# A change to a kernel

A Trainium2 kernel in Tile. Each change is traced through the code before it is run; then its result is given, and at the end why.

## The inputs

From the reference program:

~~~python
kernel_name = 'mk_conv_seq_d2_conv_nchw128_68a323'
~~~

The reference program's inputs, by name, type and shape:

~~~text
x: float32 [4, 128, 128, 128]
L0_conv_ln1_g: float32 [128]
L0_conv_ln1_b: float32 [128]
L0_conv_w_qkv: float32 [128, 384]
L0_conv_w_out: float32 [128, 128]
L0_conv_b_out: float32 [128]
L0_conv_ln2_g: float32 [128]
L0_conv_ln2_b: float32 [128]
L0_conv_w_p0: float32 [128, 256]
L0_conv_b_p0: float32 [256]
L0_conv_dw_k: float32 [256, 1, 5, 5]
L0_conv_bn_g: float32 [256]
L0_conv_bn_b: float32 [256]
L0_conv_w_p2: float32 [256, 128]
L0_conv_b_p2: float32 [128]
L1_conv_w1: float32 [128, 128, 3, 3]
L1_conv_w2: float32 [128, 128, 3, 3]
L1_conv_gamma1: float32 [128]
L1_conv_beta1: float32 [128]
L1_conv_gamma2: float32 [128]
L1_conv_beta2: float32 [128]
~~~

## The kernel

This version passes the check below. Parts that the changes do not touch are left out, as marked.

~~~python
from contextlib import ExitStack, nullcontext
import concourse.bass as bass
import concourse.tile as tile
from concourse import bass_isa, mybir
from concourse.masks import make_identity
from concourse._compat import with_exitstack
F32 = mybir.dt.float32
F8 = mybir.dt.float8e4
AF = mybir.ActivationFunctionType
ALU = mybir.AluOpType
AX = mybir.AxisListType
P = 128
HEADS = 4
HD = P // HEADS
RS = 16
STEP = RS - 2
NR = (P - RS) // STEP + 1
NT = RS * RS
RB = 4
LB = 8
NBLK = P // RB
NU2 = NBLK // 2
QW = P + 2
LN_EPS = 1e-5
BN_EPS = 1e-5
ROUND = 12582912.0
N_TAPS = 25
MAX_SCORE = 64.0
GR = 8
# ... lines 30 to 39 stand in the diff
@with_exitstack
def layers(
    ctx: ExitStack,
    tc: tile.TileContext,
    safe: bool,
    flag: bass.AP,
    x: bass.AP,
    ln1_g: bass.AP,
    ln1_b: bass.AP,
    w_qkv: bass.AP,
    w_out: bass.AP,
    b_out: bass.AP,
    ln2_g: bass.AP,
    ln2_b: bass.AP,
    w_p0: bass.AP,
    b_p0: bass.AP,
    dw_k: bass.AP,
    bn_g: bass.AP,
    bn_b: bass.AP,
    w_p2: bass.AP,
    b_p2: bass.AP,
    w1: bass.AP,
    w2: bass.AP,
    gamma1: bass.AP,
    beta1: bass.AP,
    gamma2: bass.AP,
    beta2: bass.AP,
    out: bass.AP,
):
    nc = tc.nc
    B = x.shape[0]
    PSUM = bass.MemoryType.PSUM
    tag = "s" if safe else "f"
    const = ctx.enter_context(tc.tile_pool(name=f"const_{tag}", bufs=1))
    dram = ctx.enter_context(
# ... lines 75 to 85 stand in the diff
    def vector(v, name):
        n = v.shape[0] // P
        t = vectors[:, used[0] : used[0] + n]
        used[0] += n
        nc.sync.dma_start(out=t, in_=v.rearrange("(h p) -> p h", p=P))
        return t
    nc.scalar.preload_act_table_set("natural_log_exp_and_others")
# ... lines 93 to 102 left out
    g1, b1 = vector(ln1_g, "g1"), vector(ln1_b, "b1")
# ... lines 104 to 106 left out
    g2, b2 = vector(ln2_g, "g2"), vector(ln2_b, "b2")
    wp0 = const.tile([P, 2, P], F32, name="wp0")
    nc.sync.dma_start(out=wp0, in_=w_p0.rearrange("p (h m) -> p h m", h=2))
    bp0 = vector(b_p0, "bp0")
    with (
        tc.tile_pool(name=f"prep_{tag}", bufs=1) as prep,
        tc.tile_pool(name=f"ps_p_{tag}", bufs=1, space=PSUM) as ps_p,
    ):
        center = prep.tile([P, P], F32, name="center")
        nc.vector.tensor_scalar(center, ident, -1.0 / P, None, ALU.add)
# ... lines 117 to 119 left out
        nc.tensor.matmul(pb[:, 0:1], wqkv[:, :P], b1, start=True, stop=True)
        nc.vector.tensor_copy(qb, pb[:, 0:1])
        bv = prep.tile([P, 1], F32, name="bv")
        nc.tensor.matmul(pb[:, 1:2], wqkv[:, 2 * P :], b1, start=True, stop=True)
        nc.vector.tensor_copy(bv, pb[:, 1:2])
        nc.tensor.matmul(pb[:, 2:3], wo, bv, start=True, stop=True)
        nc.vector.tensor_tensor(bo, pb[:, 2:3], bo, ALU.add)
        for h in range(2):
            nc.tensor.matmul(pb[:, 3 + h : 4 + h], wp0[:, h, :], b2, start=True, stop=True)
        nc.vector.tensor_tensor(bp0, pb[:, 3:5], bp0, ALU.add)
        nc.vector.tensor_scalar(wqkv, wqkv, g1, None, ALU.mult)
        nc.vector.tensor_scalar(wp0, wp0, g2, None, ALU.mult)
        for w in (wqkv, wp0.rearrange("p h m -> p (h m)")):
            n = w.shape[1]
            pw = ps_p.tile([P, 3 * P], F32, name="pw")
            nc.tensor.matmul(pw[:, :n], center, w, start=True, stop=True)
            nc.vector.tensor_copy(w, pw[:, :n])
    quad = const.tile([P, HEADS], F32, name="quad")
    nc.vector.tensor_reduce(quad, ident.rearrange("p (q d) -> p q d", d=32), AX.X, ALU.add)
    bands = [(b, i) for b in range(B) for i in range(NR)]
    units = [(b, 0, NG) for b in range(B - 1)] + [(B - 1, g, n) for g, n in ((0, 8), (8, 4), (12, 4))]
    sctx = ctx.enter_context(ExitStack())
# ... lines 142 to 151 stand in the diff
        )
        rp, op = pool("rp", 2), pool("op", 2)
        y2p = pool("y2p", 1)
        work, dev, xnp, xfp = pool("work", 1), pool("dev", 2), pool("xnp", 3), pool("xfp", 2)
        rowp = pool("rowp", 4, space=bass.MemoryType.DRAM)
        small = pool("small", 6)
        ps_s, ps_o, ps_m = (pool(n, k, space=PSUM) for n, k in (("ps_s", 1), ("ps_o", 1), ("ps_m", 3)))
# ... lines 159 to 247 stand in the diff
            ks = const.tile([P, 1], F32, name=f"kscale{n}")
            wq.append(q)
            kscale.append(ks)
            held = {}
            def load():
                held["w"] = scratch(9 * P)
                nc.sync.dma_start(out=held["w"], in_=w)
            def largest():
# ... lines 256 to 258 left out
                store(row[0:1, :P].rearrange("a p -> p a"), am)
            def spread():
                row = held["row"]
                held["am"] = dev.tile([P, 256], F32, name="rstd")[:, :P]
                nc.sync.dma_start(out=held["am"], in_=bass.AP(row.tensor, row.offset, [[0, P], [1, P]]))
            def scales():
                alpha = held["alpha"] = small.tile([P, 1], F32, name="alpha", bufs=2)
                nc.vector.tensor_reduce(alpha, held["am"], AX.X, ALU.max)
                nc.vector.tensor_scalar(alpha, alpha, 1e-12, None, ALU.add)
# ... lines 268 to 274 left out
            def to_int():
                nc.vector.tensor_scalar(held["w"], held["w"], ROUND, None, ALU.add)
# ... lines 277 to 283 left out
            return [load, largest, spread, clip_all, widen, to_int, to_f8]
# ... lines 285 to 291 left out
        def normalise(src, n, sel=None):
# ... lines 293 to 298 left out
                ps = ps_m.tile([P, 2, 256], F32, name="pm")
# ... lines 300 to 337 left out
            def scaled():
                xn = held.pop("xn")
                halves = [xn[:, hh * n // 2 : (hh + 1) * n // 2] for hh in range(2)]
                for hh, t in enumerate(halves):
                    by = held["all"][hh].rearrange("p q w -> p (q w)") if sel is not None else t
# ... lines 343 to 345 left out
        def store(out, in_):
            stores.append((out, in_))
        def flush(n, engine=nc.sync):
            for out, in_ in stores[:n]:
                engine.dma_start(out=out, in_=in_)
            del stores[:n]
# ... lines 352 to 385 left out
        def ln1_chunks(t, sel=None):
            chunks = []
            for at, (r, n) in enumerate(row_blocks(t)):
# ... lines 389 to 400 left out
                def project(m, hh, r=r, n=n // 2, held=held):
                    r = r + hh * n
                    pm = ps_m.tile([P, 512], F32, name="pm")
# ... lines 404 to 415 left out
        def post_begin(t):
            b, i = bands[t]
            rows = RS if i == NR - 1 else STEP
# ... lines 419 to 428 left out
        def post_chunks(t, sel=None):
            b, i = bands[t]
            chunks = []
            for at, (r, n) in enumerate(finished(t)):
# ... lines 433 to 436 left out
                def project(hh, r=r, n=n, at=at, held=held):
                    if hh == 0:
                        held["xf"] = xfp.tile([P, LB * P], F32, name="xf")
                    px = slice(hh * n // 2 * P, (hh + 1) * n // 2 * P)
                    pm = ps_m.tile([P, 512], F32, name="pm")
                    po = pm[:, : n // 2 * P]
                    product(po, wo, rows_of(ob[t], r + hh * n // 2, n // 2))
                    nc.vector.scalar_tensor_tensor(
                        held["xf"][:, px], po, bo, xr[t, at][:, px], ALU.add, ALU.add
                    )
                    if hh:
                        row = i * STEP + r
                        cut = min(n, GR - row % GR)
                        for a, z in ((0, cut), (cut, n)):
                            if z > a:
                                g, ro = divmod(row + a, GR)
                                store(
                                    xf_d[b].rearrange("p (h o g c) -> p h o g c", h=2, o=GR, c=P)[
                                        :, g // 8, ro : ro + z - a, g % 8, :
                                    ],
                                    held["xf"][:, a * P : z * P].rearrange("p (r c) -> p r c", c=P),
                                )
                def second(held=held, scaled=scaled):
                    held["xn"] = scaled()
                def p0(h, hh, r=r, n=n // 2, held=held):
                    row = i * STEP + r + hh * n
                    pm = ps_m.tile([P, 512], F32, name="pm")
# ... lines 464 to 586 stand in the diff
            def late(k):
                if k < early:
                    load(k, 2, 2, 0)
                    load(k, 1, 3, 1)
# ... lines 591 to 629 stand in the diff
            S = {}
            def begin():
                ob[t] = op.tile([P, RS, P], F32, name="ob")
            def queries(j, hs, r=0, n=RS):
                return qs[t][hs, r : r + n, j * STEP : j * STEP + RS]
            def region(src, j):
                return src[t][:, j].rearrange("p r c -> p (r c)")
            def values_in(j):
                two = range(j, min(j + 2, NR))
                pv = ps_m.tile([P, 2, 2, P], F32, name="pm")
                for m in range(len(two)):
# ... lines 641 to 645 left out
                nc.scalar.copy(v[:, : len(two)], pv[:, : len(two)])
                for m in range(len(two)):
                    S["v", j + m] = v[:, m]
            def scores(j):
                sc = [ps_s.tile([P, 2, 2, NT], F32, name=f"sc{p}") for p in range(2)]
                for kc in range(2):
                    for h in range(HEADS):
                        hs = slice(h * HD, (h + 1) * HD)
                        nc.tensor.matmul(
                            sc[h // 2][:, h % 2, kc, :].rearrange("p (r c) -> p r c", c=RS),
                            region(kr, j)[hs, kc * P : (kc + 1) * P], queries(j, hs),
# ... lines 657 to 659 left out
                for p in range(2):
                    pt = att.tile([P, 2, 2, NT], F32, name="pt")
                    nc.scalar.activation(pt, sc[p], AF.Exp)
                    S["pt", j].append(pt)
            def halves(j):
                S["sm", j] = []
                for p in range(2):
                    sm = sums.tile([P, 2, NT], F32, name=f"sm{p}")
                    pt = S["pt", j][p]
                    add = nc.vector.tensor_tensor if p else nc.gpsimd.tensor_tensor
                    add(sm, pt[:, :, 0, :], pt[:, :, 1, :], ALU.add)
                    S["sm", j].append(sm)
            def scores_safe(j):
# ... lines 673 to 677 left out
                for h in range(HEADS):
                    hs = slice(h * HD, (h + 1) * HD)
                    sc = ps_s.tile([P, 2, 2, NT], F32, name=f"sc{h % 2}")
# ... lines 681 to 706 left out
            def values(j):
                pt, v = S.pop(("pt", j)), S.pop(("v", j))
                po = ps_o.tile([P, 2, NT], F32, name="po")
                for kc in range(2):
                    for h in range(HEADS):
                        hs = slice(h * HD, (h + 1) * HD)
# ... lines 713 to 716 left out
                if not safe:
                    sm = S.pop(("sm", j))
                    for h in range(HEADS):
                        hs = slice(h * HD, (h + 1) * HD)
# ... lines 721 to 730 left out
                else:
                    rd = sums.tile([P, NT], F32, name="rd")
                    nc.vector.reciprocal(rd, po[:, 1, :])
# ... lines 734 to 737 left out
                if j:
                    seam = o[:, :, j * STEP : j * STEP + 2]
                    nc.gpsimd.tensor_tensor(seam, seam, part, ALU.add)
# ... lines 741 to 744 left out
        def beside(t, sel=None):
            one = list(early) if t else ln1_chunks(1)
            early[:] = ln1_chunks(t + 2) if t + 2 < T else []
            two = post_chunks(t - 1, sel) if t else []
            had = len(todo)
            if t >= 2:
                b, i = bands[t - 2]
                if i == NR - 1 and b < B - 1:
                    todo.extend(conv_steps(b))
                    share[0] = NR if b < B - 2 else 5
                elif b == B - 1 and i == 4:
                    todo.extend(conv_steps(B - 1))
                    share[0] = 2
                elif b == B - 1 and i == 6:
                    todo.extend(conv_steps(B))
                    share[0] = 1
            fresh = len(todo) > had
            n = len(todo) // share[0] if fresh else -(-len(todo) // max(share[0], 1))
            conv = [todo.pop(0) for _ in range(n)]
            share[0] -= 1
            a1, a2 = one if one else ([None] * 9,) * 2
            b1, b2 = two if two else ([None] * 11,) * 2
            if t == T:
                return [
                    *conv, *left, *b1[:2], *b2[:2], b1[2], b1[3], b2[2], b2[3], b1[4], b2[4], b1[5], b2[5],
                    b1[6], *b1[7:], b2[6], *b2[7:],
                ]
# ... lines 772 to 778 stand in the diff
            x2 = lambda: fetch(t, 1)
# ... lines 780 to 801 stand in the diff
                if s:
                    n = len(stores)
# ... lines 804 to 810 stand in the diff
            todo += one[n : n + 1] + two[max(n - 1, 0) : n]
        todo += band_matrices()
        share[0] = NR + 1
        for blk in row_blocks(0):
            xb[0, blk[0]] = load_rows(xp, "xt", 0, *blk)
        bng, bnb = vector(bn_g, "bng"), vector(bn_b, "bnb")
# ... lines 817 to 821 left out
        with nullcontext() if safe else tc.manual_schedule(engines=MANUAL):
            ln1_begin(0)
            sel = selector(scratch(4 * P))
            for steps in zip(*ln1_chunks(0, sel)):
                run(steps)
            last = None
            for t in range(T):
                flush(len(stores))
                scores, halves, values_in, values = attention(t)
                if t + 1 < T:
# ... lines 832 to 837 stand in the diff
                    halves(j)
                    if j == 0 and t:
                        post_begin(t - 1)
                    run(side[1])
                    if j % 2 == 0:
                        values_in(j)
# ... lines 844 to 847 left out
            assert not todo
            flush(len(stores))
            post_begin(T - 1)
            bctx.close()
            pools = [actx.enter_context(tc.tile_pool(name=f"late{n}_{tag}", bufs=n)) for n in (1, 2)]
            run(left)
            left.clear()
            flush(len(stores))
            rest = conv_rest(len(units) - 1, pools[0], pools[0], pools[1])
            run(beside(T, selector(pools[0].tile([P, 4 * P], F32, name="sel"))))
            flush(len(stores))
            rest()
    def affine(mean, var, n, gamma, beta, name):
        rs = const.tile([P, n], F32, name=f"rs{name}")
        nc.vector.tensor_scalar(rs, var, BN_EPS, None, ALU.add)
# ... lines 863 to 869 left out
    def batchnorm(st, gamma, beta, ks, times, name):
# ... lines 871 to 874 left out
        at = B * NBLK - 8
# ... lines 876 to 880 left out
        def most():
            nc.vector.bn_aggr(mv, st[:, :at, :].rearrange("p c s -> p (c s)"))
            half = at * RB * P / 2.0
# ... lines 884 to 902 left out
    with (
        nullcontext() if safe else tc.manual_schedule(engines=MANUAL),
        tc.tile_pool(name=f"bn0_{tag}", bufs=1) as bn0,
        tc.tile_pool(name=f"ps_q_{tag}", bufs=1, space=PSUM) as ps_q,
    ):
        nk = NCK * 2 * 4
# ... lines 909 to 936 left out
    if not safe:
        with (
            tc.tile_pool(name="prep2", bufs=1) as prep,
            tc.tile_pool(name="ps_p2", bufs=1, space=PSUM) as ps_p,
# ... lines 941 to 969 left out
    st1 = const.tile([P, B * NBLK, 6], F32, name="st1")
    st2 = const.tile([P, B * NBLK, 6], F32, name="st2")
# ... lines 972 to 979 left out
    U = 2 * RB * P
    units = [(b, h * GR + (k - 1) % GR) for b in range(B) for h in range(2) for k in range(GR)]
    conv_units = [(b, k) for b in range(B) for k in range(2 * GR)]
# ... lines 983 to 989 left out
    def conv3x3(pool, n, w):
        b, k = conv_units[n]
        pc = pool.tile([P, 2, RB, P], F32, name="pc")
        for h in range(2):
            for t in range(9):
                dy, dx = divmod(t, 3)
                r = first_row(k % GR + dy - 1) + k // GR * 8 + h * RB
                nc.tensor.matmul(
                    pc[:, h], w[:, t, :], q1[b][:, r : r + RB, dx : dx + P],
                    start=(t == 0), stop=(t == 8),
                )
        return pc.rearrange("p h r c -> p h (r c)")
    def stats_of(st, n, pc):
        for h in range(2):
            nc.vector.bn_stats(st[:, 2 * n + h, :], pc[:, h])
# ... lines 1005 to 1012 left out
    def gelu_stage():
        with (
            tc.tile_pool(name="ld", bufs=3) as ld,
            tc.tile_pool(name="bw", bufs=2) as bw,
            tc.tile_pool(name="ps_b", bufs=2, space=PSUM) as ps_b,
            tc.tile_pool(name="ps_c", bufs=2, space=PSUM) as ps_c,
        ):
            loaded, stores = {}, []
            def load(n):
                b, k = units[n]
                cv = ld.tile([P, 2, U], F32, name="cv")
                nc.sync.dma_start(
                    out=cv,
                    in_=cv_d[b][k // GR].rearrange("(h p) m g x -> p h (m g x)", p=P)[:, :, pixels(k % GR)],
                )
                loaded[n] = [cv]
# ... lines 1029 to 1033 left out
            def gelus(n):
                for px in (slice(0, U // 2), slice(U // 2, U)) if n == 0 else (slice(0, U),):
                    cv = loaded[n][0][:, :, px]
                    for h in range(2):
                        nc.scalar.activation(
                            cv[:, h], cv[:, h], AF.Gelu, bias=sh0[:, h : h + 1], scale=sc0[:, h : h + 1]
                        )
                    nc.scalar.activation(cv, cv, AF.Gelu)
            def second_projection(n):
                b, k = units[n]
                cv, xf = loaded.pop(n)
                pb = ps_b.tile([P, 2, RB * P], F32, name="pb")
                for m in range(2):
                    px = slice(m * RB * P, (m + 1) * RB * P)
                    for h in range(2):
                        nc.tensor.matmul(
                            pb[:, m], wp2[:, h, :], cv[:, h, px], start=(h == 0), stop=(h == 1)
                        )
                y = bw.tile([P, U], F32, name="y")
                by_phase = lambda t, e: t.rearrange("p (n e) -> p e n", e=NC)[:, 2 * e : 2 * e + 2]
                for e in range(2):
                    nc.vector.scalar_tensor_tensor(
                        by_phase(y, e), pb[:, e].rearrange("p (e n) -> p e n", e=2), bp2, by_phase(xf, e),
                        ALU.add, ALU.add,
                    )
                a = bw.tile([P, U], F32, name="a")
                nc.gpsimd.tensor_scalar(a, y, 1.0, 0.0, ALU.min, ALU.max)
                stores.append((id_d[b][:, pixels(k)], y))
                return a
            def quantise(n, a):
                b, k = units[n]
                nc.vector.tensor_scalar(a, a, 15.0, ROUND, ALU.mult, ALU.add)
                to_int(rows_in(q1[b], k), a)
            def keep(n, pc):
                b, k = conv_units[n]
                c = c1_s[:, pixels(k)] if b == B - 1 else bw.tile([P, U], F32, name="c1")
                nc.scalar.copy(c, pc.rearrange("p h n -> p (h n)"))
                if b < B - 1:
                    stores.append((c1_d[b][:, pixels(k)], c))
            for n in range(2):
                load(n)
            for n in range(2):
                load_xf(n)
# ... lines 1077 to 1083 stand in the diff
                while stores:
                    out_, in_ = stores.pop(0)
                    nc.sync.dma_start(out=out_, in_=in_)
# ... lines 1087 to 1099 stand in the diff
                nc.sync.dma_start(out=out_, in_=in_)
    def last_stages():
        with (
            tc.tile_pool(name="fp", bufs=3) as fp,
            tc.tile_pool(name="zp", bufs=4) as zp,
            tc.tile_pool(name="idp", bufs=8) as idp,
            tc.tile_pool(name="ps_d", bufs=4, space=PSUM) as ps_d,
        ):
            firsts, idt = {}, {}
            order = [
                m for k in range(NU2)
                for m in (*range((B - 1) * k, (B - 1) * (k + 1)), (B - 1) * NU2 + k)
            ]
            def load_first(n):
                b, k = units[n]
                if b == B - 1:
                    firsts[n] = c1_s[:, pixels(k)]
                else:
                    firsts[n] = fp.tile([P, U], F32, name="c1l")
                    nc.sync.dma_start(out=firsts[n], in_=c1_d[b][:, pixels(k)])
            def load_id(at):
                b, k = conv_units[order[at]]
                idt[at] = idp.tile([P, U], F32, name="idt")
                nc.sync.dma_start(out=idt[at], in_=id_d[b][:, pixels(k)])
# ... lines 1124 to 1130 stand in the diff
                    load_id(n // 4)
                if n < len(units):
                    a = firsts.pop(n)
                    parts = (slice(0, RB), slice(RB, 2 * RB)) if n == 0 else (slice(0, 2 * RB),)
# ... lines 1135 to 1144 stand in the diff
                    b, k = units[n]
                    for h in parts:
                        px = slice(h.start * P, h.stop * P)
                        nc.vector.tensor_scalar(a[:, px], a[:, px], 15.0, ROUND, ALU.min, ALU.add)
                        to_int(rows_in(q1[b], k)[:, h], a[:, px])
                if n == len(units) - 1:
                    most2()
            sc2, sh2 = rest2()
            stores = []
            for at, n in enumerate(order):
                b, k = conv_units[n]
                pc = conv3x3(ps_d, n, wq[1]).rearrange("p h n -> p (h n)") if b < B - 1 else c1_s[:, pixels(k)]
                z = zp.tile([P, U], F32, name="z")
                nc.scalar.activation(z, pc, AF.Identity, bias=sh2, scale=sc2)
                nc.vector.tensor_tensor(z, z, idt.pop(at), ALU.add)
                if at + 8 < len(order):
                    load_id(at + 8)
                nc.sync.dma_start(
                    out=out[b, :, k // GR * 64 + k % GR : k // GR * 64 + 64 : GR, :],
# ... lines 1164 to 1168 left out
def conv_seq_kernel(tc: tile.TileContext, *args: bass.AP):
    nc = tc.nc
    with tc.tile_pool(name="flag", bufs=1) as fp:
# ... lines 1172 to 1182 left out
def kernel(**inputs):
# ... lines 1184 to 1190 left out
    for name in _INS:
# ... lines 1192 to 1197 left out
        args.append(nc.dram_tensor(f"in_{name}_dram", a.shape, _mybir.dt.from_np(a.dtype), kind="ExternalInput").ap())
    args.append(nc.dram_tensor("out_0_dram", tuple(inputs["x"].shape), _mybir.dt.float32, kind="ExternalOutput").ap())
# ... lines 1200 to 1203 left out
~~~

## The check

Each version is built for the chip and then run in the instruction-level simulator with its race detector on. The run must end, and the outputs must be finite and agree with the reference within bounds. A version can fail by a data race, a semaphore race, a deadlock, NaN or inf, wrong values, a read of memory that it has not written, or a refusal by the build. The simulator fills memory that was never written with NaN and refuses most reads of bytes that still belong to an earlier tile. Tile gives a tile its slot at its first write; tiles of one tag take their slots in the order in which the code first writes them, while other ready work may be reordered; a deadlock over slots is found when the kernel is built.

## Change 1, to the kernel above

~~~diff
--- before.py
+++ after.py
@@ -30,10 +30,10 @@
 NG = P // GR
 NC = 4
 CW = P // NC
-CX = CW + 1
-KD = NC * (GR + 4)
+IW = P // 2
+KD = 2 * (GR + 4)
+NS = 16
 NCK = 8
-LAG = 4
 MANUAL = {mybir.EngineType.PE, mybir.EngineType.Activation, mybir.EngineType.DVE, mybir.EngineType.SP}
 def row_chunks(start, stop, n=RB):
     return [(r, min(n, stop - r)) for r in range(start, stop, n)]
@@ -75,11 +75,11 @@
         tc.tile_pool(name=f"dram_{tag}", bufs=1, space=bass.MemoryType.DRAM)
     )
     xf_d = [dram.tile([P, P * P], F32, name=f"xf_d{b}") for b in range(B)]
-    y2_d = [dram.tile([NC * GR, 2 * P, NG + 1, CX], F32, name=f"y2_d{b}") for b in range(B)]
+    y2_d = [dram.tile([2 * GR, 2 * P, NG + 1, IW], F32, name=f"y2_d{b}") for b in range(B)]
     cv_d = [dram.tile([2, 2 * P, 32, NG // 2, CW], F32, name=f"cv_d{b}") for b in range(B)]
-    dw_d = dram.tile([2 * NCK, KD, 2, 16 * 32], F32, name="dw_d")
-    pad_d = dram.tile([2 * GR + 3, 2 * NC + 3, 2 * P], F32, name="pad_d")
-    band_d = dram.tile([32, 2, KD, 2 * P], F32, name="band_d")
+    dw_d = dram.tile([NS, 4, 32, 4, 4 * 32], F32, name="dw_d")
+    pad_d = dram.tile([3 * GR - 1, 11, 2 * P], F32, name="pad_d")
+    band_d = dram.tile([32, 4, 32, 2 * P], F32, name="band_d")
     c1_d = [dram.tile([P, P * P], F32, name=f"c1_d{b}") for b in range(B - 1)]
     id_d = [dram.tile([P, P * P], F32, name=f"id_d{b}") for b in range(B)]
     vectors, used = const.tile([P, 24], F32, name="vectors"), [0]
@@ -142,10 +142,9 @@
     stp = sctx.enter_context(tc.tile_pool(name=f"st0_{tag}", bufs=1))
     st0 = stp.tile([P, NCK, 2, 4, len(units), 6], F32, name="st0")
     mvp = stp.tile([P, 2, NCK * 2 * 4], F32, name="mvp")
-    def chunk_stats(k):
-        flat = st0[:, k].rearrange("p a j n s -> p (a j) (n s)")
-        for m in range(8):
-            nc.vector.bn_aggr(mvp[:, :, 8 * k + m], flat[:, m, :])
+    def channel_stats(at):
+        flat = st0.rearrange("p k a j n s -> p (k a j) (n s)")
+        nc.vector.bn_aggr(mvp[:, :, at], flat[:, at, :])
     with ExitStack() as actx:
         pool = lambda name, bufs, **k: actx.enter_context(
             tc.tile_pool(name=f"{name}_{tag}", bufs=bufs, **k)
@@ -159,89 +158,87 @@
         bctx = actx.enter_context(ExitStack())
         pool = lambda name, bufs: bctx.enter_context(tc.tile_pool(name=f"{name}_{tag}", bufs=bufs))
         xp, yp, sums = pool("xp", 2), pool("yp", 2), pool("sums", 1)
-        up, cp = pool("up", 3), pool("cp", 2)
+        up, wp, cp = pool("up", 3), pool("wp", 4), pool("cp", 4)
         att, attn_t, attn_v = pool("att", 2 if safe else 4), pool("attn_t", 2), pool("attn_v", 2)
-        y2t = [[y2p.tile([P, RB, NC * CX], F32, name=f"y2_{h}{n}") for n in range(2)] for h in range(2)]
-        for t in (*y2t[0], *y2t[1]):
-            nc.gpsimd.memset(t, 0.0)
+        y2t = [[y2p.tile([P, RB, 2, IW], F32, name=f"y2_{h}{n}") for n in range(2)] for h in range(2)]
         stores = []
         xb, xr, yr, qs, kr, ob = {}, {}, {}, {}, {}, {}
         def scratch(n):
-            return up.tile([P, 4 * (NG + 1) * CX], F32, name="u")[:, :n]
+            return up.tile([P, 2 * NG * IW], F32, name="u")[:, :n]
         def band_matrices():
             held = {}
             def zeros():
-                zero = scratch(48 * CX)
+                zero = scratch(24 * IW)
                 nc.gpsimd.memset(zero, 0.0)
                 held["taps"] = taps = scratch(2 * P)[:N_TAPS]
                 nc.sync.dma_start(out=taps, in_=dw_k.rearrange("c o i j -> (o i j) c"))
-                n = (2 * GR + 3) * (2 * NC + 3) * 2 * P // P
+                n = (3 * GR - 1) * 11 * 2 * P // P
                 nc.sync.dma_start(
                     out=pad_d.rearrange("y x c -> (y x c)").rearrange("(p n) -> p n", p=P),
                     in_=zero[:, :n],
                 )
                 held["zero"] = zero
             def edges(b):
-                step = (NG + 1) * CX
-                for m, n, g in ((0, 2 * NC, 0), (2 * NC, 6 * NC, NG)):
+                step = (NG + 1) * IW
+                for m, n, g in ((0, 4, 0), (4, 2 * GR - 4, NG)):
                     n = 2 * n
                     nc.sync.dma_start(
                         out=bass.AP(
-                            y2_d[b].tensor, y2_d[b][m, 0, g, 0:1].offset, [[n * step, P], [step, n], [1, CX]]
+                            y2_d[b].tensor, y2_d[b][m, 0, g, 0:1].offset, [[n * step, P], [step, n], [1, IW]]
                         ),
-                        in_=held["zero"][:, : n * CX].rearrange("p (n x) -> p n x", x=CX),
+                        in_=held["zero"][:, : n * IW].rearrange("p (n x) -> p n x", x=IW),
                     )
             def padded_taps():
                 for dy in range(5):
                     nc.sync.dma_start(
-                        out=pad_d[GR - 1 + dy, NC - 1 : NC + 4, :],
+                        out=pad_d[GR - 1 + dy, 3:8, :],
                         in_=held["taps"][5 * dy : 5 * dy + 5, :],
                     )
-            def by_outputs(ro, a):
+            def by_outputs(ro):
                 for eo in range(NC):
                     nc.sync.dma_start(
-                        out=band_d[NC * ro + eo].rearrange("s (r a e) c -> a s r (e c)", a=2, e=2)[a],
+                        out=band_d[NC * ro + eo].rearrange("s (r e) c -> s r (e c)", e=2),
                         in_=bass.AP(
                             pad_d.tensor,
-                            pad_d[GR - 1 - ro, NC - 1 + 2 * (1 - a) - eo, 0:1].offset,
-                            [[NC * 2 * P, 2], [(2 * NC + 3) * 2 * P, GR + 4], [1, 4 * P]],
+                            pad_d[GR - 1 - ro, 3 - eo, 0:1].offset,
+                            [[2 * 2 * P, 4], [11 * 2 * P, 16], [1, 4 * P]],
                         ),
                     )
-            def load(c, s):
-                by_m = scratch(32 * 64)[:KD].rearrange("p (m c) -> p m c", m=32)
+            def load(i):
+                held[i] = by_m = scratch(32 * 64).rearrange("p (m c) -> p m c", m=32)
                 nc.sync.dma_start(
-                    out=by_m, in_=band_d[:, s, :, c : c + 64].rearrange("m p c -> p m c")
-                )
-                held[c, s] = by_m
-            def turn(c, s, half):
+                    out=by_m,
+                    in_=band_d[:, :, :, 64 * i : 64 * i + 64].rearrange("m s p c -> (s p) m c"),
+                )
+            def turn(i, half):
                 if half == 0:
-                    held["c"] = scratch(32 * 64)[:KD]
-                by_m, by_c = held[c, s], held["c"]
+                    held["c"] = scratch(32 * 64)
+                by_m, by_c = held[i], held["c"]
                 nc.vector.tensor_copy(
                     by_c[:, half * 1024 : half * 1024 + 1024].rearrange("p (c m) -> p m c", m=32),
                     by_m[:, :, 32 * half : 32 * half + 32],
                 )
                 if half:
-                    del held[c, s]
-                    nc.sync.dma_start(
-                        out=dw_d[c // 16 : (c + 64) // 16, :, s, :].rearrange("k p n -> p k n"),
-                        in_=by_c.rearrange("p (k n) -> p k n", n=16 * 32),
-                    )
+                    del held[i]
+                    for sh in range(4):
+                        nc.sync.dma_start(
+                            out=dw_d[:, i, :, sh, :].rearrange("k p n -> p k n"),
+                            in_=by_c[32 * sh : 32 * sh + 32].rearrange("p (k n) -> p k n", k=NS),
+                        )
             def several(*steps):
                 def run_all():
                     for s in steps:
                         s()
                 return run_all
             each = lambda f, args: [lambda a=a: f(*a) for a in args]
-            pieces = [(c, s) for c in range(0, 2 * P, 64) for s in range(2)]
             steps = [zeros, *each(edges, [(b,) for b in range(B)]), padded_taps, lambda: None]
-            steps += each(by_outputs, [(ro, a) for ro in range(GR) for a in range(2)])
-            steps += [lambda: None, lambda: load(*pieces[0])]
-            for n, p in enumerate(pieces):
+            steps += each(by_outputs, [(ro,) for ro in range(GR)])
+            steps += [lambda: None, lambda: load(0)]
+            for i in range(4):
                 steps.append(
-                    several(lambda p=p: turn(*p, 0), *each(load, pieces[n + 1 : n + 2]))
-                )
-                steps.append(lambda p=p: turn(*p, 1))
+                    several(lambda i=i: turn(i, 0), *each(load, [(i + 1,)] if i < 3 else []))
+                )
+                steps.append(lambda i=i: turn(i, 1))
             return steps
         def quantised(n, w):
             q = const.tile([P, 9, P], F8, name=f"wq{n}")
@@ -464,123 +461,125 @@
                     product(pm[:, : n * P], wp0[:, h, :], held["xn"][hh])
                     y = y2t[h].pop(0)
                     y2t[h].append(y)
-                    to = y[:, :n].rearrange("p r (a f x) -> p r a f x", a=2, x=CX)
-                    by = pm[:, : n * P].rearrange("p (r x a f) -> p r a f x", r=n, a=2, f=2)
                     nc.scalar.activation(
-                        to[:, :, 0, :, :CW], by[:, :, 0], AF.Identity, bias=bp0[:, h : h + 1]
-                    )
-                    nc.vector.tensor_scalar(
-                        to[:, :, 1, :, 1:], by[:, :, 1], bp0[:, h : h + 1], None, ALU.add
+                        y[:, :n],
+                        pm[:, : n * P].rearrange("p (r c e) -> p r e c", r=n, e=2),
+                        AF.Identity, bias=bp0[:, h : h + 1],
                     )
                     cut = min(n, GR - (row + 2) % GR)
                     for a, z in ((0, cut), (cut, n)):
                         if z > a:
                             g, r0 = divmod(row + 2 + a, GR)
                             store(
-                                y2_d[b][NC * r0 : NC * (r0 + z - a), h * P : (h + 1) * P, g, :].rearrange(
-                                    "q p x -> p q x"
+                                y2_d[b][2 * r0 : 2 * (r0 + z - a), h * P : (h + 1) * P, g, :].rearrange(
+                                    "m p x -> p m x"
                                 ),
-                                y[:, a:z].rearrange("p r (q x) -> p (r q) x", x=CX),
+                                y[:, a:z].rearrange("p r e x -> p (r e) x"),
                             )
                 chunks.append(
                     [lambda p=project: p(0), lambda p=project: p(1), squares, variance, deviation, spread, second]
                     + [lambda p=p0, h=h, hh=hh: p(h, hh) for hh in range(2) for h in range(2)]
                 )
             return chunks
-        def weights(wt, k, jj, n, dma):
-            for half in range(2):
-                dma(
-                    out=wt[64 * half : 64 * half + KD].rearrange("p s c m -> p s (c m)"),
-                    in_=dw_d[2 * k + half, :, :, 256 * jj : 256 * (jj + n)],
-                )
-        def depthwise(outs, wt, ut, n):
-            for j in range(n // 4):
-                for s in range(2):
-                    for half in range(2):
-                        hs = slice(64 * half, 64 * half + KD)
-                        for q in range(4):
-                            c = 4 * j + q
-                            nc.tensor.matmul(
-                                outs[half][32 * q : 32 * q + 32, j],
-                                wt[hs, s, c, :], ut[hs, c, : outs[half].shape[2], s : s + CW],
-                                start=(s == 0), stop=(s == 1),
-                            )
+        def depthwise(outs, wt, ut):
+            for s, (a, z) in ((1, (0, CW)), (0, (1, CW)), (3, (0, CW - 1)), (2, (0, CW))):
+                for i in range(4):
+                    hs = slice(32 * i, 32 * i + KD)
+                    for q in range(4):
+                        nc.tensor.matmul(
+                            outs[i][32 * q : 32 * q + 32, :, a:z],
+                            wt[hs, s, q, :], ut(q)[hs, :, 2 * a + s - 1 : 2 * z + s - 2 : 2],
+                            start=(s == 1), stop=(s == 2),
+                        )
         def fetch_input(ut, b, g, ch, below):
             n, ng = ut.shape[1:3]
-            rows = 4 if below else GR
-            for half in range(2):
-                to = ut[64 * half + NC * GR * below : 64 * half + NC * (GR * below + rows)]
-                src = y2_d[b][0 : NC * rows, ch + 16 * half : ch + 16 * half + n]
-                if ng > NG:
-                    m = (n * ng - below) * CX
+            m = 8 if below else 2 * GR
+            for i in range(4):
+                at = 32 * i + 2 * GR * below
+                c = 64 * i + ch
+                nc.sync.dma_start(
+                    out=ut[at : at + m].rearrange("p c g x -> p c (g x)"),
+                    in_=y2_d[b][:m, c : c + n, g + below : g + below + ng].rearrange("p c g x -> p c (g x)"),
+                )
+        def results(b, g, ng, i, k):
+            gh = -(-ng // 8)
+            return bass.AP(
+                cv_d[b].tensor,
+                cv_d[b][g // 8, 64 * i + 4 * k, 0, g % 8, 0:1].offset,
+                [[8 * CW, P], [2 * P * 32 * 8 * CW, gh], [1, ng // gh * CW]],
+            )
+        def stat(i, k, n):
+            return st0.rearrange("p k a j n s -> p (k a j) n s")[:, NS * i + k, n, :]
+        def conv_steps(n):
+            b, g0, ng = units[n]
+            nk = max(1, 8 // ng)
+            nu = max(1, ng // 8)
+            ahead = {16: 1, 8: 3, 4: 2}[ng]
+            steps, U, W = [], {}, {}
+            def load(at):
+                k = nk * at
+                W[at] = []
+                for m in range(nk):
+                    wt = wp.tile([P, 4, 4, 32], F32, name="w")
                     nc.sync.dma_start(
-                        out=to.rearrange("p c g x -> p (c g x)")[:, :m],
-                        in_=bass.AP(src.tensor, src.offset + below * CX, [src.ap[0], [1, m]]),
+                        out=wt.rearrange("p s c m -> p (s c m)"), in_=dw_d[k + m].rearrange("i p s n -> (i p) (s n)")
                     )
-                else:
-                    nc.sync.dma_start(
-                        out=to.rearrange("p c g x -> p c (g x)"),
-                        in_=src[:, :, g + below : g + below + ng].rearrange("p c g x -> p c (g x)"),
+                    W[at].append(wt)
+                nc_ = 4 * nk // nu
+                U[at] = []
+                for m in range(nu):
+                    ut = scratch(nc_ * ng * IW).rearrange("p (c g x) -> p c g x", c=nc_, g=ng)
+                    U[at].append(ut)
+                    for below in range(2):
+                        fetch_input(ut, b, g0, 4 * k + nc_ * m, below)
+            def products(at):
+                us, ws = U.pop(at), W.pop(at)
+                nc_ = 4 * nk // nu
+                sc = [ps_s.tile([P, 2, 2, NT], F32, name=f"sc{p}") for p in range(2)]
+                w = ng * CW
+                banks = [
+                    sc[i // 2][:, i % 2].rearrange("p a n -> p (a n)")[:, : nk * w] for i in range(4)
+                ]
+                for m in range(nk):
+                    depthwise(
+                        [t[:, m * w : (m + 1) * w].rearrange("p (g x) -> p g x", x=CW) for t in banks],
+                        ws[m],
+                        lambda q: us[(4 * m + q) // nc_][:, (4 * m + q) % nc_],
                     )
-        def conv_steps(n, ahead=2):
-            b, g0, ng = units[n]
-            nc_ = min(8, 64 // ng)
-            tiles = [(k, jj, c) for k in range(NCK) for jj in range(2) for c in range(0, 8, nc_)]
-            steps, U, W = [], {}, {}
-            nj = nc_ // 4
-            def load(at):
-                k, jj, c = tiles[at]
-                if c == 0:
-                    W[k, jj] = up.tile([P, 2, 8, 32], F32, name="w")
-                    weights(W[k, jj], k, jj, 1, nc.sync.dma_start)
-                gl = NG + 1 if ng == NG else ng
-                U[at] = ut = scratch(nc_ * gl * CX).rearrange("p (c g x) -> p c g x", c=nc_, g=gl)
-                for below in range(2):
-                    fetch_input(ut, b, g0, 32 * k + 8 * jj + c, below)
-            def products(at):
-                k, jj, c0 = tiles[at]
-                ut, wt = U.pop(at), W[k, jj]
-                pc = [ps_m.tile([P, nj, ng, CW], F32, name="pm") for _ in range(2)]
-                depthwise(pc, wt[:, :, c0:], ut, nc_)
-                for half in range(2):
-                    cv = cp.tile([P, nj, ng, CW], F32, name=f"c{half}")
-                    nc.scalar.copy(
-                        cv.rearrange("p j g x -> p (j g x)"), pc[half].rearrange("p j g x -> p (j g x)")
-                    )
-                    for j in range(nj):
-                        nc.vector.bn_stats(
-                            st0[:, k, half, 2 * jj + c0 // 4 + j, n, :], cv[:, j].rearrange("p g x -> p (g x)")
-                        )
-                        ch = 32 * k + 16 * half + 8 * jj + c0 + 4 * j
+                for i in range(4):
+                    cv = cp.tile([P, 2 * NT], F32, name="c")[:, : nk * w]
+                    (nc.vector.tensor_copy if i // 2 else nc.scalar.copy)(cv, banks[i])
+                    for m in range(nk):
+                        k = nk * at + m
+                        cm = cv[:, m * w : (m + 1) * w]
+                        nc.vector.bn_stats(stat(i, k, n), cm)
                         gh = -(-ng // 8)
-                        store(
-                            bass.AP(
-                                cv_d[b].tensor,
-                                cv_d[b][g0 // 8, ch, 0, g0 % 8, 0:1].offset,
-                                [[8 * CW, P], [2 * P * 32 * 8 * CW, gh], [1, ng // gh * CW]],
-                            ),
-                            cv[:, j].rearrange("p (h g) x -> p h (g x)", h=gh),
-                        )
+                        store(results(b, g0, ng, i, k), cm.rearrange("p (h n) -> p h n", h=gh))
             def begin():
+                flush(len(stores))
                 for at in range(ahead):
                     load(at)
             steps.append(begin)
-            for at in range(len(tiles)):
+            for at in range(NS // nk):
                 def one(at=at):
-                    if at + ahead < len(tiles):
-                        load(at + ahead)
+                    if at not in U:
+                        load(at)
                     products(at)
+                    if at + ahead < NS // nk:
+                        later.append(lambda: load(at + ahead) if at + ahead not in U else None)
                 steps.append(one)
             return steps
         def conv_rest(n, w_t, u_t, c_t):
             b, g0, ng = units[n]
-            early = 3
+            early, nk = 2, 4
             def load(k, g, m, below):
-                fetch_input(U[k][:, :, g : g + m], b, g0 + g, 32 * k, below)
-            U = [u_t.tile([P, 16, ng, CX], F32, name=f"u{k}") for k in range(NCK)]
-            W = [w_t.tile([P, 2, 16, 32], F32, name=f"w{k}") for k in range(NCK)]
-            for k in range(NCK):
-                weights(W[k], k, 0, 2, nc.gpsimd.dma_start)
+                fetch_input(U[k][:, :, g : g + m], b, g0 + g, 4 * nk * k, below)
+            U = [u_t.tile([P, 4 * nk, ng, IW], F32, name=f"u{k}") for k in range(NS // nk)]
+            W = w_t.tile([P, NS, 4, 4, 32], F32, name="wr")
+            nc.gpsimd.dma_start(
+                out=W.rearrange("p k s c m -> p k (s c m)"),
+                in_=dw_d.rearrange("k i p s n -> (i p) k (s n)"),
+            )
             for k in range(early):
                 load(k, 0, 2, 0)
                 load(k, 0, 1, 1)
@@ -591,39 +590,44 @@
                 else:
                     load(k, 0, 4, 0)
                     load(k, 0, 4, 1)
-            def step(k):
-                sc = ps_s.tile([P, 2, 2, NT], F32, name=f"sc{k % 2}")
-                pc = [
-                    sc[:, half].rearrange("p a n -> p (a n)").rearrange("p (j g x) -> p j g x", j=4, g=ng)
-                    for half in range(2)
-                ]
-                depthwise(pc, W[k], U[k], 16)
-                for half in range(2):
-                    cv = c_t.tile([P, 4, ng, CW], F32, name=f"c{half}")
-                    nc.scalar.copy(
-                        cv.rearrange("p j g x -> p (j g x)"), pc[half].rearrange("p j g x -> p (j g x)")
+            def step(at):
+                w = ng * CW
+                if at % 2:
+                    banks = [ps_m.tile([P, 512], F32, name="pm") for _ in range(3)]
+                    banks.append(ps_o.tile([P, 2, NT], F32, name="po").rearrange("p a n -> p (a n)"))
+                else:
+                    sc = [ps_s.tile([P, 2, 2, NT], F32, name=f"sc{p}") for p in range(2)]
+                    banks = [sc[i // 2][:, i % 2].rearrange("p a n -> p (a n)") for i in range(4)]
+                for m in range(2):
+                    k = 2 * at + m
+                    depthwise(
+                        [t[:, m * w : (m + 1) * w].rearrange("p (g x) -> p g x", x=CW) for t in banks],
+                        W[:, k], lambda q: U[k // nk][:, 4 * (k % nk) + q],
                     )
-                    for j in range(4):
-                        nc.vector.bn_stats(
-                            st0[:, k, half, j, n, :], cv[:, j].rearrange("p g x -> p (g x)")
-                        )
-                    engine = (nc.sync, nc.scalar)[half]
-                    engine.dma_start(
+                for i in range(4):
+                    cv = c_t.tile([P, 2, w], F32, name=f"c{i}")
+                    (nc.vector.tensor_copy if i // 2 else nc.scalar.copy)(
+                        cv.rearrange("p m n -> p (m n)"), banks[i][:, : 2 * w]
+                    )
+                    for m in range(2):
+                        nc.vector.bn_stats(stat(i, 2 * at + m, n), cv[:, m])
+                    k = 2 * at
+                    (nc.scalar if i // 2 else nc.sync).dma_start(
                         out=bass.AP(
                             cv_d[b].tensor,
-                            cv_d[b][g0 // 8, 32 * k + 16 * half, 0, g0 % 8, 0:1].offset,
-                            [[8 * CW, P], [4 * 32 * 8 * CW, 4], [1, ng * CW]],
+                            cv_d[b][g0 // 8, 64 * i + 4 * k, 0, g0 % 8, 0:1].offset,
+                            [[8 * CW, P], [4 * 32 * 8 * CW, 2], [1, w]],
                         ),
-                        in_=cv.rearrange("p j g x -> p j (g x)"),
+                        in_=cv,
                     )
+                for i in range(4):
+                    for m in range(2):
+                        channel_stats(NS * i + 2 * at + m)
             def run_all():
-                for k in range(4):
+                for k in range(NS // nk):
                     late(k)
-                for k in range(NCK):
-                    step(k)
-                    chunk_stats(k)
-                    if k + 4 < NCK:
-                        late(k + 4)
+                for at in range(NS // 2):
+                    step(at)
             return run_all
         def attention(t):
             b, i = bands[t]
@@ -772,7 +776,7 @@
             c = [[] for _ in range(NR)]
             d = [[] for _ in range(NR)]
             twice = len(conv) > NR
-            for j in sorted((1, 3, 5, 7, 8, 4, 6, 2, 0)[: len(conv)]):
+            for j in sorted((4, 8, 2, 6, 0, 1, 5, 3, 7)[: len(conv)]):
                 c[j] = [conv.pop(0)]
                 d[j] = [conv.pop(0)] if twice and j and conv else []
             x1 = lambda: fetch(t, 0)
@@ -780,22 +784,25 @@
             f, left[:] = list(left), b2[7:]
             s1 = early[0][0] if early else None
             plan = [
-                ([a1[1]], [], f, [*c[0], a1[2]]),
+                ([a1[1]], [], f if fresh else [*c[0], *f], [a1[2], *(c[0] if fresh else [])]),
                 ([], [a1[3], *c[1]], [], [a2[0]]),
-                ([a2[1]], [a1[4]], b1[:2], [*c[2], a2[2]]),
+                ([a2[1]], [a1[4]], [*c[2], *b1[:2]], [a2[2]]),
                 ([], [a2[3], *c[3]], [], [b1[2]]),
-                ([b1[3]], [a2[4]], [*a1[5:], *b2[:2]], [*c[4], b1[4]]),
+                ([b1[3]], [a2[4]], [*c[4], *a1[5:], *b2[:2]], [b1[4]]),
                 ([], [b1[5], *c[5]], [], [b2[2]]),
-                ([b2[3]], [b1[6]], a2[5:], [*c[6], b2[4]]),
+                ([b2[3]], [b1[6]], [*c[6], *a2[5:]], [b2[4]]),
                 ([], [b2[5], x1, *c[7]], [], []),
-                ([], [b2[6], x2], b1[7:], [*c[8], s1]),
+                ([], [b2[6], x2], [*c[8], *b1[7:]], [s1]),
             ]
             if t == 0:
                 plan[0] = ([], [], [], [*c[0], *a1[:3]])
             if t <= NR:
                 left[:] = [*b1[9:], *b2[7:]]
                 full = (f[:3], f[3:], b1[:2], a1[5:7], a1[7:], b2[:2], a2[5:7], a2[7:], b1[7:9])
-                plan = [(one, two, w, four) for (one, two, three, four), w in zip(plan, full)]
+                plan = [
+                    (one, two, [*(c[j] if j % 2 == 0 and j + t else []), *w], four)
+                    for j, ((one, two, three, four), w) in enumerate(zip(plan, full))
+                ]
             return [(one, two, three, four + d[j]) for j, (one, two, three, four) in enumerate(plan)]
         def run(steps):
             for s in steps:
@@ -804,7 +811,7 @@
                     s()
                     flush(n)
         T = len(bands)
-        todo, share, left, early = [], [0], [], []
+        todo, share, left, early, later = [], [0], [], [], []
         wq, kscale = [], []
         one, two = quantised(0, w1), quantised(1, w2)
         for n in range(len(one) + 1):
@@ -832,6 +839,8 @@
                     ln1_begin(t + 1)
                 for j, side in enumerate(beside(t)):
                     scores(j)
+                    while later:
+                        later.pop(0)()
                     if last:
                         last()
                     run(side[0])
@@ -1077,7 +1086,8 @@
             gelus(0)
             before1()
             before2()
-            for n in range(len(units) + LAG):
+            lag = 3
+            for n in range(len(units) + lag):
                 if n + 2 < len(units):
                     load(n + 2)
                     load_xf(n + 2)
@@ -1087,13 +1097,13 @@
                 if n + 1 < len(units):
                     gelus(n + 1)
                 a = second_projection(n) if n < len(units) else None
-                if n >= LAG:
-                    pc = conv3x3(ps_c, n - LAG, wq[0])
+                if n >= lag:
+                    pc = conv3x3(ps_c, n - lag, wq[0])
                 if a is not None:
                     quantise(n, a)
-                if n >= LAG:
-                    stats_of(st1, n - LAG, pc)
-                    keep(n - LAG, pc)
+                if n >= lag:
+                    stats_of(st1, n - lag, pc)
+                    keep(n - lag, pc)
                 if n == len(units) - 1:
                     most1()
             for out_, in_ in stores:
@@ -1124,7 +1134,8 @@
             for n in range(2):
                 load_first(n)
             sc1, sh1 = rest1()
-            for n in range(len(units) + LAG):
+            lag = 4
+            for n in range(len(units) + lag):
                 if n + 2 < len(units):
                     load_first(n + 2)
                 if n % 4 == 3 and n // 4 < 8:
@@ -1135,10 +1146,10 @@
                     for h in parts:
                         px = slice(h.start * P, h.stop * P)
                         nc.scalar.activation(a[:, px], a[:, px], AF.Relu, bias=sh1, scale=sc1)
-                if n >= LAG:
-                    b, k = conv_units[n - LAG]
-                    pc = conv3x3(ps_d, n - LAG, wq[1])
-                    stats_of(st2, n - LAG, pc)
+                if n >= lag:
+                    b, k = conv_units[n - lag]
+                    pc = conv3x3(ps_d, n - lag, wq[1])
+                    stats_of(st2, n - lag, pc)
                     if b == B - 1:
                         nc.scalar.copy(c1_s[:, pixels(k)], pc.rearrange("p h n -> p (h n)"))
                 if n < len(units):
~~~

### Trace

Step 1, hunks in order.
- Constants: `CX` and `LAG` go; `IW`=64, `KD`=24, `NS`=16 come.
- DRAM: `y2_d` [16,256,17,64], `dw_d` [16,4,32,4,128], `pad_d` [23,11,256], `band_d` [32,4,32,256].
- `chunk_stats` becomes `channel_stats(at)`.
- Pools: new `wp` (4), `cp` 4; `y2t` loses its memset; `scratch` is 2048 floats.
- Band matrices are rebuilt in four pieces.
- `p0` becomes one ACT write.
- `depthwise` uses four row groups, `conv_steps` uses `ps_s` banks and `later`, `conv_rest` uses `ps_s` or `ps_m`+`ps_o`.
- The plan moves conv steps.
- `gelu_stage` gets lag 3; `last_stages` keeps 4.

Step 2, zeros and edges. `zero` has 24*64=1536 columns; the `pad_d` fill takes 23*11*256/128=506. Edges: 4 planes give n=8, 128*8=1024=4*256 rows; 12 planes give n=24, 3072=12*256, 24*64=1536 columns. Padded rows 0 and 1 are planes 0..3 of g=0; image rows 126 and 127 land at padded 128 and 129, g=16, planes 0..3; planes 4..15 there are zeroed. Fetches below read 8 planes at g+1, at most g=16. Every byte read has a writer.

Step 3, taps. Output 4n+eo needs input 4n+eo+dx-2. Column c=2n+s-1, phase e, gives dx=2s+e-eo. `pad_d[GR - 1 - ro, 3 - eo, 0:1]` with steps of two x for s reads x=3-eo+2s+e=3+dx, matching `3:8`. Rows: 7-ro+r=7+dy. Extremes: row 7+15=22 of 23, x 3+7=10 of 11. All 32 rows of each `band_d` block are written, so the unused rows 24..31 hold finite data.

Step 4, transposition. `load(i)` fills 128 partitions (s p), 32*64=2048 floats. `turn` sets position c*32+m for 64 channels; the store splits k=16 by n=128, so `dw_d[k,i,p,s,32q+m]` is channel 64i+4k+q. Slots of tag "u": by_m, c, next by_m make three; the next c takes the slot whose copy is done, the next load waits for the store of the old c. Both are earlier work. No cycle.

Step 5, activation store. `y[:, :n]` is [P,n,2,64]; the PSUM view is r, e, c with steps 128, 1, 2. Nothing relied on the removed memset, as both phases are written in full and the edge columns are now skipped by `depthwise`. Planes 2*r0+e match partitions 0..15, and below planes begin at 16.

Step 6, `depthwise` slices. s=1: 0:63:2, 32 columns. s=0 on 1..31: 1:62:2, 31 columns, last 61. s=3 on 0..30: 2:63:2, 31 columns. s=2: 1:64:2, 32 columns, last 63. Widths agree and c=2n+s-1 holds; skipped columns are the image's zero padding. s=1 starts over the whole width, so later taps accumulate onto set bits. Operands are 24 partitions at 32i, outputs at 32q.

Step 7, banks. Do row groups meet in one bank? The Trainium skill's PSUM page says different row tiles must not write one bank at once. `sc[i // 2][:, i % 2]` is 512 floats, one bank per i; odd steps of `conv_rest` use three `pm` and one `po`, also one per i. With nk=2, the start for m=1 clears the bank's bits in that quadrant, but m=0 has finished its four taps by then, and the same page says only bits are cleared. No loss.

Step 8, fetches. ng=16: nu=2, nc_=2, 2*16*64=2048; ng=8: 4*8*64=2048; ng=4: nk=2, nc_=8, 2048. All fit. `us[(4 * m + q) // nc_]` with channel offset 4k+nc_*m gives 4k+4m+q. Weights in flight: 1, 3 and 4 tiles against 4 of `wp`. For ng=16 a second load needs four "u" slots of three, but it is issued after `products(at)`, so its fourth waits only for matmuls already issued.

Step 9, `later`. It runs after the next `scores(j)`, and the next conv step is at a later j, so at+ahead is loaded once. If two steps shared a j with ng=16 (ahead 1), the second would load for itself and the stale entry would fetch again: wasted, unread tiles, no wrong data. `at` is bound by the default argument.

Step 10, freshness of `y2_d`. Previous `left` runs as f. When fresh, c[0] stands in the fourth list after f, and `begin` calls `flush(len(stores))` before its loads. Unit (8,4) needs padded rows to 99, image row 97; bands 0..6 give 98 rows. Early loads of the rest need padded row 111, row 109; bands through 7 give 112 rows.

Step 11, could "c" slots lock? At t=T-1 the a-steps are None. `products(0)` at j=1 leaves eight deferred stores in four tiles; `products(1)` at j=2 wants four new ones before those stores are traced. The copies wait for stores on SP. Those stores follow on SP after load(2), which needs only weights freed by `products(0)` and a free third "u" slot; the stores themselves need only older copies. ACT and DVE stall, SP proceeds. Not a cycle. Lines 844 to 847 are left out.

Step 12, `ps_s` sharing. Conv matmuls follow exp of scores(j) on PE and ACT, and the copies precede the next scores. Each wait points to older work.

Step 13, outputs. `results` starts at channel 64i+4k with 128 partitions at 256: q*32+m. Statistics index 16i+k means channel 4(16i+k); formerly 8k+4a+j meant 4(8k+4a+j). The consumer's order stands. `channel_stats` visits all 64 indices over eight steps.

Step 14, `conv_rest`. U is 4*16 KiB=64 KiB (formerly 8*8448 bytes), W 32 KiB as before, c 8 KiB as before. `U[k // nk][:, 4 * (k % nk) + q]` is channel 4k+q. `late` runs for all four after the last flush.

Step 15, lag 3. Units come in phase order 7,0,1,...,6 per half. Convolution j at n=j+3 has positions up to j+2 quantised, and needs phases j-1, j, j+1, the last at position j+2. Seam: j=7 needs unit 8, position 9, at n=10, positions to 9. j=8 needs position 10 at n=11. j=15 needs position 15. `most1` uses 32B-8 statistics; 32B-6 are ready. Exact but sufficient.

Step 16, weighing. No fault was found. The riskiest access is lag 3 reading `q1` right behind its writer; `quantise(n, a)` in the preceding trip closes it. Second is the four-slot "c" tag of step 11. The forecast is a pass, with residual risk in slot handling and unseen lines.

Verdict before the run: it passes the check (chance of passing: 80 in 100).

### Result

The version passed the check. It also gave the right result on a Trainium2 chip.

## Why change 1 passed

A near version produced NaN or inf:

~~~text
NonfiniteError: y2_d3_71 has 3072 nan elements, 18.75%
~~~

From that version to this one:

~~~diff
--- before.py
+++ after.py
@@ -557,4 +557,5 @@
                         store(results(b, g0, ng, i, k), cm.rearrange("p (h n) -> p h n", h=gh))
             def begin():
+                flush(len(stores))
                 for at in range(ahead):
                     load(at)
~~~

`conv_steps` reads `y2_d` soon after the projection steps that fill it, and `run` issues a step's stores only after the next step: `n = len(stores)`, `s()`, `flush(n)`. When `todo` is fresh, `c[0]` stands in the fourth list after `f`, the held-back `p0` steps; only `a1[2]` is listed between them, and it is None in the last band. If `begin` is the next step, its loads would be issued ahead of the last `p0` store. `flush(len(stores))` in `begin` issues that store first.

The near version lacks only this line, and its message fits. A `below` fetch has 8 planes; for `(8, 4)` it covers 8 channels, 4 groups and 64 columns, 16384 elements, and 3072 is 18.75% of them. That equals 3 rows × 2 phases × 8 channels × 64 columns. Likely these are padded rows 97 to 99 (image rows 95 to 97), the last half block of band 6, for the upper 128 channels. `finished` is left out, so the block split is inferred.

The other units escape: for b < B-1 `begin` lands at j=4 or j=2, and `(0, 8)` needs nothing past image row 65. The rule, from the code and the message: a load issued before the store it depends on reads unwritten DRAM, where nothing has written those rows before.

The trace in hindsight. The forecast was right. Step 10 decided it: it quotes `flush(len(stores))` before the loads of `begin`, with c[0] after f, and the row it needs for unit (8,4), image row 97, the last of the 98 given, is among the rows the near version likely lacked. It did not say that the last `p0` store is still pending there, and step 16 ranked lag 3 as riskiest instead.



Step 11 rested on left-out lines 844 to 847, and step 10's row order on `finished`, also left out. The pass settles the slot doubts of steps 8 and 11 and the lag doubt of step 15; the right chip result agrees with steps 6 and 7.

To carry over. When a change moves a step that loads from DRAM next to steps whose stores are queued and issued one step late, check that the queue is flushed before the first load, for every unit and band where the load directly follows.
